# A change to a kernel

A Trainium2 kernel in raw Bass. Each change is traced through the code before it is run; then its result is given, and at the end why.

## The inputs

From the reference program:

~~~python
kernel_name = 'mk_adj_preln_d1_adj_256_38f256'
_drawn_inputs = setup_inputs
def setup_inputs(seed: int = 0):
    np.random.seed(seed)
    _w = jnp.asarray
    def _rec_inputs():
        import jax
        import jax.numpy as jnp
        _gk = jax.random.key(seed)
        x = -0.0005207 + 1.001 * jax.random.normal(jax.random.fold_in(_gk, 1), (8192, 256), jnp.float32)
        _w = (1.0 + jnp.arange(8192, dtype=jnp.float32)) ** -0.5
        _w = _w / _w.mean()
        _pij = jnp.clip(0.000488281 * _w[:, None] * _w[None, :], 0.0, 1.0)
        _a = jax.random.uniform(jax.random.fold_in(_gk, 2), (8192, 8192)) < _pij
        _a = jnp.logical_or(_a, jnp.eye(8192, dtype=bool))
        _af = _a.astype(jnp.float32)
        adj = _af
        return x, adj
    x, adj = _rec_inputs()
    def _L0_gnn_setup():
        import jax, jax.numpy as jnp
        import numpy as np
        N = 8192
        F = 256
        NEG_INF = -9000000000000000.0
        ALPHA = 0.2
        THRESH = 1e-06
        key = jax.random.key(seed)
        k1, k2, k3, k4 = jax.random.split(key, 4)
        x = jax.random.normal(k1, (N, F), jnp.float32)
        h0 = jax.random.normal(k2, (N, F), jnp.float32)
        limit = float(np.sqrt(6.0 / (2 * F + 1)) * 1.414)
        a = jax.random.uniform(k3, (2 * F, 1), jnp.float32, -limit, limit)
        temp = jnp.zeros((5,), jnp.float32)
        adj = jax.random.bernoulli(k4, 0.005, (N, N)).astype(jnp.float32)
        adj = jnp.maximum(adj, jnp.eye(N, dtype=jnp.float32))
        return {'x': x, 'h0': h0, 'a': a, 'temp': temp, 'adj': adj, 'l': 1}
    _L0_gnn_all = _L0_gnn_setup()
    _L0_gnn_in = {k: v for k, v in _L0_gnn_all.items() if k in ('h0', 'a', 'temp', )}
    del _L0_gnn_all
    return {
        "x": x,
        "adj": adj,
        "L0_gnn_h0": _L0_gnn_in["h0"],
        "L0_gnn_a": _L0_gnn_in["a"],
        "L0_gnn_temp": _L0_gnn_in["temp"],
    }
def setup_inputs(seed=0):
    import zlib
    import numpy as np
    out = dict(_drawn_inputs(seed))
    spreads = {'L0_gnn_temp': (0.0, 0.8)}
    factors = {}
    for name, (base, spread) in spreads.items():
        noise = np.random.default_rng([zlib.crc32(name.encode()), seed]).standard_normal(out[name].shape)
        drawn = base * np.exp(spread * noise) if base else spread * noise
        out[name] = jnp.asarray(drawn.astype(out[name].dtype))
    for name, factor in factors.items():
        out[name] = (out[name] * factor).astype(out[name].dtype)
    return out
~~~

## The kernel

This version passes the check below. Parts that the changes do not touch are left out, as marked.

~~~python
import concourse.bass as bass
from concourse import mybir
from contextlib import ExitStack
fp32 = mybir.dt.float32
i32 = mybir.dt.int32
bf16 = mybir.dt.bfloat16
ALU = mybir.AluOpType
ACT = mybir.ActivationFunctionType
AX = mybir.AxisListType
def adj_preln_kernel(nc, x, adj, h0, a, temp, out):
    N, F = x.shape
    P = 128
    NT = N // P
    AUG = F + 8
    COL_F2, COL_F1 = F, F + 1
# ... lines 16 to 20 left out
    CP = N // CW // 2
    K = 24
    KR = 16
    KG = 4
    RING = 4
    FW = 512
# ... lines 27 to 29 left out
    OUT = float(2 * N)
# ... lines 31 to 33 left out
    THRESH = 1e-6
    EPS = 1e-5
    ctx = ExitStack()
    with ctx:
        def sb(name, shape, dt=fp32):
            return ctx.enter_context(nc.sbuf_tensor(name, shape, dt))
        def pb(name, shape, dt=fp32):
            return ctx.enter_context(nc.psum_tensor(name, shape, dt))
        def sem(name):
            return ctx.enter_context(nc.semaphore(name))
        haug_d = nc.dram_tensor("haug_d", (N, AUG), fp32).ap()
        feat_d = nc.dram_tensor("feat_d", (N, F), fp32).ap()
# ... lines 46 to 49 left out
        a_row = sb("a_row", [P, 2 * F])
# ... lines 51 to 56 left out
        INVZ = sb("INVZ", [P, NT])
        ROWS = sb("ROWS", [P, NT])
        IDX = sb("IDX", [P, NT, KR], i32)
        JT = sb("JT", [P, NT], i32)
        WGT = sb("WGT", [P, NT, KR])
        ROWE = sb("ROWE", [P, NT])
# ... lines 63 to 76 left out
        X = R[:, 0:2 * GT * F].rearrange("p (u b f) -> p u b f", u=2, b=GT)
        HO = 2 * GT * F
# ... lines 79 to 83 left out
        FB = R[:, 6 * CW:6 * CW + 2 * CB * F].rearrange("p (u b f) -> p u b f", u=2, b=CB)
# ... lines 85 to 88 left out
        KS1, KC = KR + 1, KR + 2
        G = R[:, 0:2 * KS1 * AUG].rearrange("p (u k f) -> p u k f", u=2, k=KS1)
        KF = KS1 * F
        W2F = W2[:].rearrange("p u n -> p (u n)")
        RINGS = [(R[:] if v < 2 else W2F)[:, (v % 2) * KF:(v % 2 + 1) * KF].rearrange("p (k f) -> p k f", k=KS1) for v in range(RING)]
        XR, H0R, FR, OR = (W2F[:, 2 * KF + i * RING * F:2 * KF + (i + 1) * RING * F].rearrange("p (v f) -> p v f", v=RING) for i in range(4))
        RWR = W2F[:, 2 * KF + 4 * RING * F:2 * KF + 4 * RING * F + RING * P].rearrange("p (v e) -> p v e", v=RING)
        TR = W2F[:, 2 * KF + 4 * RING * F + RING * P:2 * KF + 4 * RING * F + RING * P + 2 * F].rearrange("p (u f) -> p u f", u=2)
        SG = sb("SG", [P, 2, N], bf16)
        FOLD = sb("FOLD", [P, NB, P], bf16)
        TRI = sb("TRI", [P, P], bf16)
        ONESB = sb("ONESB", [P, P], bf16)
        IOTAE = sb("IOTAE", [P, P])
        IOTA1 = sb("IOTA1", [P, P])
        NEGD = sb("NEGD", [P, KC])
        PIDX = sb("PIDX", [P, 1])
        ABOVE = sb("ABOVE", [P, 1])
        DEG = sb("DEG", [P, 2, 2])
        FOUND = sb("FOUND", [P, K])
        KI = sb("KI", [P, K], i32)
        CI = sb("CI", [P, K], i32)
        KS = sb("KS", [P, K], i32)
        CODE = sb("CODE", [P, K], i32)
        NCODE = sb("NCODE", [P, K], i32)
        LOW = sb("LOW", [P, K], i32)
        BITS = sb("BITS", [P, 2 * K])
        E9 = sb("E9", [P, 2, K], i32)
        TWO = sb("TWO", [P, K])
        JK = sb("JK", [P, 2, 2 * K])
        TOPR = sb("TOPR", [P, K])
        ONES_K = sb("ONES_K", [P, K])
# ... lines 120 to 125 stand in the diff
        RC = sb("RC", [P, KC], bf16)
        KE = sb("KE", [P, 2])
        VE = sb("VE", [P, 1])
        MASKD = sb("MASKD", [P, 2, KR])
        PENM = sb("PENM", [P, 2, K])
        IDT = sb("IDT", [P, RING], i32)
        IDR = sb("IDR", [P, RING, KR], i32)
        WSR = sb("WSR", [P, RING, KR])
        M24 = sb("M24", [P, K])
        U = sb("U", [P, KR])
        JNKW = sb("JNKW", [P, K])
        JNKV = sb("JNKV", [P, K])
        JNKD = sb("JNKD", [P, KS1])
        JNKP = sb("JNKP", [P, KC])
        ZB = sb("ZB", [P, P], bf16)
        IDS = sb("IDS", [P, 2, KR], i32)
        HTS = sb("HTS", [P, 2, AUG])
        FTS = sb("FTS", [P, 2, F])
        XHO = sb("XHO", [P, 3, 2, F])
        XTS, H0S, OTS = (XHO[:, i] for i in range(3))
        KB = XHO[:, 0:2].rearrange("p a b f -> p a (b f)")
        COLS = XHO[:, 2].rearrange("p a f -> p (a f)")[:, 0:FW // 2].bitcast(bf16)
# ... lines 148 to 161 left out
        jnk = SG[:].rearrange("p u w -> p (u w)")[:, 0:2 * GT * F].rearrange("p (b f) -> p b f", f=F)
# ... lines 163 to 166 left out
        T0 = sb("T0", [P, F])
        XT, H0T, OT, FT, T2 = XTS[:, 0], H0S[:, 0], OTS[:, 0], FTS[:, 0], FTS[:, 1]
        TP = [pb(f"TP{u}", [P, CW]) for u in range(2)]
        ACCS = [pb(f"ACC{u}", [P, 2 * F])[:, 0:F] for u in range(2)]
        ACC = ACCS[0]
        MISC = pb("MISC", [P, 4 * P])
        MOV = pb("MOV", [P, 4 * P])
        SUMS, SPR = TP[0][:, FW:FW + 2 * KC], TP[1][:, FW:FW + K + 2]
        SPW = MISC[:, 0:K]
        KP = [TP[u][:, 0:FW] for u in range(2)]
        class Steps:
            def __init__(self, eng, s, base, per):
                self.eng, self.s, self.base, self.per, self.k = eng, s, base, per, 0
            def mark(self, ins):
                self.k += 1
                ins.then_inc(self.s, 1)
            def need(self):
                self.eng.wait_ge(self.s, self.base + self.k)
            def __call__(self, ins):
                self.mark(ins)
                self.need()
            def end(self):
                assert self.k == self.per, self.k
# ... lines 190 to 213 left out
        with nc.Block() as block:
            @block.sync
            def _(sp):
                sp.dma_start(SELF[:], adj.rearrange("a b -> (a b)")[0:N * N:N + 1].rearrange("(t p) -> p t", p=P), allow_slow_non_contiguous=True).then_inc(diag_loaded, 16)
                sp.dma_start(a_row[:], a.rearrange("f one -> one f").broadcast_to([P, 2 * F])).then_inc(consts_loaded, 16)
                sp.dma_start(temp_b[:], temp.rearrange("(one k) -> one k", one=1).broadcast_to([P, 5])).then_inc(consts_loaded, 16)
                with sp.Fori(0, NG // 2) as q:
                    for u in range(2):
                        sp.wait_ge(x_free[u], q + 1)
                        sp.dma_start(X[:, u], x_g[bass.ds(2 * q + u, 1)].rearrange("g p b f -> (g p) b f")).then_inc(x_loaded[u], 16)
                for u in range(2):
                    for h in range(2):
                        sp.dma_start(W2[:, u, h * HALF:(h + 1) * HALF], adj[u * P:(u + 1) * P, h * HALF:(h + 1) * HALF]).then_inc(adj_loaded[u][h], 16)
                sp.wait_ge(f2_copied, 1)
                sp.dma_start(f2_d, f2t[:]).then_inc(f2_stored, 16)
                sp.wait_ge(f2_stored, 16)
            @block.gpsimd
            def _(pool):
                nc.gpsimd.memset(zeros[:], 0.0)
                nc.gpsimd.memset(H[:, :, :, F + 2:AUG], 0.0).then_inc(pads_set, 1)
                nc.gpsimd.memset(R[:, HO + 2 * GT * AUG:], 0.0)
                nc.gpsimd.memset(ONES_K[:], 1.0)
                nc.gpsimd.memset(ABOVE[:], -2.0 ** -27)
                nc.gpsimd.iota(KB[:, 0], pattern=[[1, FW]], base=-FW // 2, channel_multiplier=0, allow_small_or_imprecise_dtypes=True)
# ... lines 238 to 243 stand in the diff
                nc.gpsimd.memset(kcc[:], 0.0)
                nc.gpsimd.iota(NEGD[:], pattern=[[-1, KC]], base=0, channel_multiplier=0, allow_small_or_imprecise_dtypes=True)
                nc.gpsimd.iota(PIDX[:], pattern=[[0, 1]], base=-1, channel_multiplier=1, allow_small_or_imprecise_dtypes=True)
                nc.gpsimd.iota(ED[:, K:K + 1], pattern=[[0, 1]], base=1, channel_multiplier=1, allow_small_or_imprecise_dtypes=True)
                nc.gpsimd.iota(JSELF[:], pattern=[[P, NT]], base=127 * FW, channel_multiplier=1, allow_small_or_imprecise_dtypes=True).then_inc(tri_set, 1)
                pool.wait_ge(tri_set, 1)
                nc.gpsimd.memset(NEGD[:, 0:1], 2.0 ** 20)
                nc.gpsimd.affine_select(out=TRI[:], in_=TRI[:], compare_op=ALU.is_gt, fill=0.0, base=0,
                                        pattern=[[1, P]], channel_multiplier=-1)
                nc.gpsimd.iota(back[:], pattern=[[-1, NT]], base=NT, channel_multiplier=0, allow_small_or_imprecise_dtypes=True)
                nc.gpsimd.memset(ident[:], 0.0).then_inc(ident_made, 1)
                pool.wait_ge(ident_made, 1)
                nc.gpsimd.affine_select(out=ident[:], in_=ident[:], compare_op=ALU.not_equal, fill=1.0, base=0,
                                        pattern=[[-1, P]], channel_multiplier=1).then_inc(ident_made, 1)
                for u in range(2):
                    pool.sem_inc(h_free[u], 1)
                with pool.Fori(0, NG // 2) as q:
                    for u in range(2):
                        pool.wait_ge(h_done[u], q + 1)
                        pool.dma_start(haug_g[bass.ds(2 * q + u, 1)].rearrange("g p b f -> (g p) b f"), H[:, u]).then_inc(h_stored[u], 16)
                    for u in range(2):
                        pool.wait_ge(h_stored[u], 16 * q + 16)
                        pool.sem_inc(h_free[u], 1)
            @block.scalar
            def _(act):
                act.wait_ge(consts_loaded, 32)
                nc.scalar.activation(coe[:], temp_b[:], ACT.Exp, scale=-1.0).then_inc(exp_made, 1)
                for u in range(2):
                    act.sem_inc(x_free[u], 1)
                with act.Fori(0, NG // 2) as q:
                    for u in range(2):
# ... lines 275 to 278 left out
                        for b in range(GT):
                            ins = nc.scalar.activation(H[:, u, b, 0:F], X[:, u, b], ACT.Relu,
# ... lines 281 to 291 left out
            def _(dve):
                PER = 9
                dve.wait_ge(exp_made, 1)
                step = Steps(dve, prep_step, 0, 4)
# ... lines 296 to 306 left out
                with dve.Fori(0, NG // 2) as q:
                    for u in range(2):
                        step = Steps(dve, prep_step, 4 + (2 * q + u) * PER, PER)
# ... lines 310 to 314 left out
                        nc.vector.tensor_tensor(mv[:, 1], st[:, :, 1], st[:, :, 4], ALU.subtract)
                        step(nc.vector.tensor_tensor(mv[:, 2], st[:, :, 2], st[:, :, 5], ALU.add))
                        nc.vector.tensor_tensor(mv[:, 3], mv[:, 1], mv[:, 1], ALU.mult)
                        step(nc.vector.tensor_scalar(mv[:, 4], mv[:, 2], 1.0 / F, EPS, ALU.mult, ALU.add))
# ... lines 319 to 329 left out
                        for b in range(GT):
                            for k, (col, w) in enumerate(((COL_F1, a_row[:, 0:F]), (COL_F2, a_row[:, F:2 * F]))):
                                ins = nc.vector.scalar_tensor_tensor(jnk[:, 2 * b + k], H[:, u, b, 0:F], 1.0, w, ALU.mult, ALU.mult,
                                                                     accum_out=H[:, u, b, col:col + 1])
# ... lines 334 to 339 left out
                dve.wait_ge(diag_loaded, 16)
                step = Steps(dve, self_step, 0, 6)
                step.mark(nc.vector.tensor_scalar(SELF[:], SELF[:], 0.0, None, ALU.is_gt))
                step(nc.vector.tensor_tensor(SSELF[:], F1[:], F2[:], ALU.add))
                step(nc.vector.scalar_tensor_tensor(SSELF[:], SSELF[:], ALPHA, SSELF[:], ALU.mult, ALU.max))
                step(nc.vector.tensor_scalar(SELF2[:], SELF[:], 2 * NEG, -NEG, ALU.mult, ALU.add))
                step(nc.vector.tensor_tensor(SSELF[:], SSELF[:], SELF2[:], ALU.min))
                step(nc.vector.tensor_scalar(SELF2[:], SELF[:], 2.0, float(-N), ALU.mult, ALU.add))
                step.end()
        def feat_steps(step, acc, hrow, invz, rows, coef, t, ft):
            step(nc.vector.tensor_tensor(coef, one_m[:, 2:3], rows, ALU.subtract))
            step(nc.vector.tensor_scalar(t, hrow, coef, None, ALU.mult))
            step(nc.vector.scalar_tensor_tensor(t, acc, invz, t, ALU.mult, ALU.add))
            step(nc.vector.tensor_scalar(ft, t, -THRESH, THRESH, ALU.max, ALU.min))
            return nc.vector.tensor_tensor(ft, t, ft, ALU.subtract)
        sg_ready = [[sem(f"sg_ready{u}{h}") for h in range(2)] for u in range(2)]
        folded = sem("folded")
        keys_taken = [sem(f"keys_taken{u}") for u in range(2)]
        own_h_loaded = [sem(f"own_h_loaded{u}") for u in range(2)]
        counts_ready = sem("counts_ready")
        sums_made = sem("sums_made")
        ctl_ready = sem("ctl_ready")
        edges_ready = sem("edges_ready")
# ... lines 363 to 368 stand in the diff
        top_ready = sem("top_ready")
        w_made = sem("w_made")
        sums_ready = sem("sums_ready")
        w_spread = sem("w_spread")
        we_made = sem("we_made")
        rw_ready = sem("rw_ready")
        diag_ready = sem("diag_ready")
        prod_ready = sem("prod_ready")
        feat_made = sem("feat_made")
        feat_kept = [sem(f"feat_kept{u}") for u in range(2)]
        s1_step = sem("s1_step")
        s2_step = sem("s2_step")
        s3_step = sem("s3_step")
        def turns(eng, body, head, stop, last):
            for t in range(head):
                body(t, t // 2, t % 2, lambda l: 0 <= t - l < NT)
            with eng.Fori(head // 2, stop // 2) as q:
                for u in range(2):
                    body(2 * q + u, q, u, lambda l: True)
            for t in range(stop, last):
                body(t, t // 2, t % 2, lambda l: 0 <= t - l < NT)
        def earlier(t, q, u, l):
            return t - l, q - (l + 1 - u) // 2, (u + l) % 2
        def at_least(eng, s, v):
            if not (isinstance(v, int) and v <= 0):
                eng.wait_ge(s, v)
# ... lines 395 to 398 left out
        def gather_slots(pool, t, g, ids, table, w, arrived):
# ... lines 400 to 407 left out
            def some(k):
                for i in range(k, k + KG):
                    one(i)
                if k + KG < KR:
# ... lines 412 to 416 left out
        def gather_tail(pool, g, idt, table, w, arrived):
            pool.indirect_dma_start(out=g[:, KR, 0:w], out_offset=None, in_=table,
                                    in_offset=bass.IndirectOffsetOnAxis(ap=idt, axis=0),
                                    bounds_check=N - 1, oob_is_err=False).then_inc(arrived, 16)
        def each_slot(eng, t, do):
# ... lines 422 to 426 left out
                    eng.nop()
            def some(k):
                for i in range(k, k + KG):
                    one(i)
                if k + KG < KR:
                    with eng.If(slots > k + KG + 1):
                        some(k + KG)
                    with eng.Else():
                        eng.nop()
            some(0)
        def diagonals(act, t, u, weights, done):
            each_slot(act, t, lambda k: nc.scalar.mul(DG[:, u, k], ident[:], weights[:, k:k + 1]))
            act.drain().then_inc(done, 1)
        def products(pe, t, u, g, rw, done):
            nc.tensor.matmul(ACCS[u], ZB[:], COLS[:, 0:F], start=True, stop=False)
            each_slot(pe, t, lambda k: nc.tensor.matmul(ACCS[u], DG[:, u, k], g[:, k, 0:F], start=False, stop=False))
            nc.tensor.matmul(ACCS[u], rw, g[:, KR, 0:F], start=False, stop=True).then_inc(done, 1)
        def half(h):
            return slice(h * HALF, (h + 1) * HALF)
        with nc.Block() as block:
            @block.sync
            def _(sp):
# ... lines 449 to 459 stand in the diff
                            sp.wait_ge(sg_ready[u][h], q + 2)
                            sp.dma_start(W2[:, u, half(h)], adj[bass.ds(t * P + 4 * P, P), half(h)]).then_inc(adj_loaded[u][h], 16)
                for u in range(2):
                    for h in range(2):
                        sp.wait_ge(sg_ready[u][h], 1)
                        sp.dma_start(W2[:, u, half(h)], adj[(2 + u) * P:(3 + u) * P, half(h)]).then_inc(adj_loaded[u][h], 16)
                turns(sp, body, 4, NT - 4, NT + 4)
                for u in range(2):
                    sp.wait_ge(feat_kept[u], 16 * (NT // 2))
            @block.scalar
            def _(act):
                def signs(t, q, u):
                    at_least(act, keys_taken[u], q)
                    for h in range(2):
                        act.wait_ge(adj_loaded[u][h], 16 * q + 16)
                        nc.scalar.activation(SG[:, u, half(h)], W2[:, u, half(h)], ACT.Sign, scale=2.0 ** 100,
                                             bias=ABOVE[:], accum_out=DEG[:, u, h:h + 1]).then_inc(sg_ready[u][h], 1)
                def weights(t, q, u):
                    act.wait_ge(top_ready, t + 1)
                    nc.scalar.activation(WS[:, u], SCR[:, u], ACT.Exp, bias=msm[:, u, 1:2],
                                         accum_out=msm[:, u, 2:3]).then_inc(w_made, 1)
                    act.wait_ge(w_made, t + 1)
                    nc.scalar.activation(WQ[:], WS[:, u], ACT.Square, accum_out=msm[:, u, 3:4])
                    nc.scalar.copy(SW[:, bass.ds(t, 1)], WS[:, u, K:K + 1]).then_inc(sums_ready, 1)
                    nc.scalar.copy(WGT[:, bass.ds(t, 1)].rearrange("p a k -> p (a k)"), WS[:, u, 0:KR])
                    diagonals(act, t, u, WS[:, u], diag_ready)
                def body(t, q, u, live):
                    if live(2):
                        weights(*earlier(t, q, u, 2))
                    if live(-2):
                        signs(t + 2, q + 1, u)
                for u in range(2):
                    signs(u, 0, u)
                turns(act, body, 2, NT - 2, NT - 2)
                with act.Fori(NT // 2 - 2, NT // 2) as q:
                    for u in range(2):
                        weights(2 * q + u, q, u)
# ... lines 497 to 509 stand in the diff
                    at_least(pe, keys_taken[u], q)
                    nc.tensor.matmul(KP[u], FOLD[:, 0], COLS[:], start=True, stop=False)
                    for h in range(2):
                        pe.wait_ge(sg_ready[u][h], q + 1)
                        for b in range(h * NB // 2, (h + 1) * NB // 2):
                            ins = nc.tensor.matmul(KP[u], FOLD[:, b], SG[:, u, b * FW:(b + 1) * FW], start=False, stop=(b == NB - 1))
                    ins.then_inc(folded, 1)
# ... lines 517 to 522 stand in the diff
                    if live(-1):
                        fold(t + 1, q + u, 1 - u)
                    if live(2):
                        pe.wait_ge(w_made, tb + 1)
                        nc.tensor.matmul(SPW, RE[:, ub], WS[:, ub, 0:K], start=True, stop=True).then_inc(w_spread, 1)
                        pe.wait_ge(diag_ready, tb + 1)
                        pe.wait_ge(rw_ready, tb + 1)
                        products(pe, tb, ub, G[:, ub], RW[:, ub], prod_ready)
                    if live(0):
                        pe.wait_ge(counts_ready, t + 1)
                        nc.tensor.matmul(SUMS[:, 0:KC], ONESB[:], RC[:], start=True, stop=True)
                        nc.tensor.matmul(SUMS[:, KC:2 * KC], TRI[:], RC[:], start=True, stop=True).then_inc(sums_made, 1)
                        pe.wait_ge(edges_ready, t + 1)
                        nc.tensor.matmul(SPR, RE[:, u], ED[:], start=True, stop=True).then_inc(spread, 1)
                pe.sem_inc(prod_ready, 2)
                fold(0, 0, 0)
                turns(pe, body, 2, NT - 2, NT + 2)
            @block.vector
            def _(dve):
                IOTAK = IOTAE[:, 0:K]
                ts, tt, stt = nc.vector.tensor_scalar, nc.vector.tensor_tensor, nc.vector.scalar_tensor_tensor
                mx, swap = nc.vector.max, nc.vector.match_replace
                def body(t, q, u, live):
# ... lines 546 to 552 stand in the diff
                    deg, want, empty, n, neq, base, n_all, D, pre, left, end = (cnt[:, i:i + 1] for i in range(11))
                    invz, q_z, row, coef = (s[:, i:i + 1] for i in range(4, 8))
                    ke, kb = KE[:, u:u + 1], KE[:, ub:ub + 1]
                    scr = SCR[:, ub, 0:K]
                    if on:
                        dve.wait_ge(folded, t + 1)
                        A_.mark(tt(deg, DEG[:, u, 0:1], DEG[:, u, 1:2], ALU.add))
                    if on_b:
                        dve.wait_ge(gathered[ub], arrival_of(dve, tb))
                        ts(M24[:], IOTAK, kb, G[:, ub, KR, COL_F2:COL_F2 + 1], ALU.is_equal, ALU.mult)
                        tt(U[:], G[:, ub, 0:KR, COL_F2], MASKD[:, ub], ALU.mult).then_inc(parts_ready, 1)
                    if on:
                        A_.mark(mx(FOUND[:, 0:8], KP[u]))
                        A_.need()
                        tt(want, deg, SELF2[:, col], ALU.subtract)
                        swap(KB[:, 0], FOUND[:, 0:8], KP[u], EMPTY).then_inc(keys_taken[u], 1)
                        dve.wait_ge(keys_taken[u], q + 1)
                    if on_b:
                        dve.wait_ge(moved, tb + 1)
                        B_.mark(ts(scr, MOV[:, 0:K], F1[:, cb], None, ALU.add))
                    if on:
                        A_.mark(mx(FOUND[:, 8:16], KB[:, 0]))
                        A_.need()
                    if on_b:
                        B_.need()
                        B_.mark(stt(scr, scr, ALPHA, scr, ALU.mult, ALU.max))
                    if on:
                        A_.mark(swap(KB[:, 1], FOUND[:, 8:16], KB[:, 0], EMPTY))
                        A_.need()
                    if on_b:
                        B_.need()
                        ts(SCR[:, ub, K:K + 1], SSELF[:, cb], 0.0, None, ALU.add)
                        B_.mark(tt(scr, scr, PENM[:, ub], ALU.min))
                    if on:
                        A_.mark(mx(FOUND[:, 16:24], KB[:, 1]))
                        A_.need()
                    if on_b:
                        B_.need()
                        B_.mark(nc.vector.reduce_max(m[:, 0:1], SCR[:, ub], AX.X))
                    if on:
                        A_.mark(nc.vector.tensor_copy(KI[:], FOUND[:]))
                    if on_b:
                        B_.need()
                        nc.vector.tensor_scalar_mul(m[:, 1:2], m[:, 0:1], -1.0).then_inc(top_ready, 1)
                    if on:
                        A_.need()
                        ts(CI[:], KI[:], FW - 1, None, ALU.bitwise_and)
                        A_.mark(ts(KS[:], KI[:], 9, None, ALU.arith_shift_right))
                    if on_c:
                        dve.wait_ge(sums_ready, tc + 1)
                        C_.mark(nc.vector.reciprocal(invz, s[:, 2:3]))
                    if on:
                        A_.need()
                        ts(NCODE[:], KS[:], -1.0, -2.0 ** (NB - 1), ALU.mult, ALU.add)
                        ts(BITS[:, 0:K], KS[:], 2.0 ** (NB - 1), None, ALU.add)
                        A_.mark(ts(CODE[:], KS[:], 2.0 ** (NB - 1), None, ALU.add))
                    if on_c:
                        C_.need()
                        C_.mark(tt(q_z, s[:, 3:4], invz, ALU.mult))
                    if on:
                        A_.need()
                        A_.mark(tt(LOW[:], CODE[:], NCODE[:], ALU.bitwise_and))
                    if on_c:
                        C_.need()
                        C_.mark(stt(row, q_z, 0.5, invz, ALU.mult, ALU.mult))
                    if on:
                        A_.need()
                        A_.mark(nc.vector.tensor_copy(BITS[:, K:2 * K], LOW[:]))
# ... lines 621 to 628 stand in the diff
                                   ALU.logical_shift_right, ALU.logical_shift_left))
                    if on_c:
                        C_.need()
                        C_.mark(stt(coef, SW[:, cc], invz, coef, ALU.mult, ALU.add))
                    if on:
                        A_.need()
                        tt(TWO[:], E9[:, 1], E9[:, 0], ALU.is_lt)
                        tt(JK[:, 0, 0:K], E9[:, 0], CI[:], ALU.add)
                        A_.mark(tt(JK[:, 0, K:2 * K], E9[:, 1], CI[:], ALU.add))
                    if on_b:
                        dve.wait_ge(w_spread, tb + 1)
                        stt(JNKW[:], IOTAK, kb, SPW, ALU.is_equal, ALU.mult, accum_out=m[:, 8:9]).then_inc(we_made, 1)
                    if on:
                        A_.need()
# ... lines 643 to 649 stand in the diff
                        A_.mark(stt(JK[:, 0], JK[:, 0], JSELF[:, col], JK[:, 0], ALU.not_equal, ALU.mult))
                        A_.need()
# ... lines 652 to 678 stand in the diff
                        ts(empty, deg, float(-N), DENSE, ALU.is_equal, ALU.mult)
                        A_(mx(TOPR[:, 16:24], JK[:, 0]))
                        A_(ts(TOP[:], TOPR[:], J0, 0.0, ALU.subtract, ALU.max))
                        A_(stt(VAL[:], TOP[:], 0.0, ONES_K[:], ALU.is_gt, ALU.mult, accum_out=n))
                        stt(base, n, 1.0, empty, ALU.add, ALU.add)
                        A_(stt(neq, n, 2.0, want, ALU.mult, ALU.not_equal))
                        A_.mark(stt(n_all, neq, DENSE, base, ALU.mult, ALU.add))
                        A_.mark(stt(ED[:, 0:K], TOP[:], 1.0 + OUT, VAL[:], ALU.subtract, ALU.mult))
                        A_.need()
# ... lines 688 to 694 stand in the diff
                        A_.mark(stt(JNKP[:], IOTAE[:, 0:KC], D, SUMS[:, KC:2 * KC], ALU.is_equal, ALU.mult, accum_out=pre))
                        ts(FLG[0:1, col], SUMS[0:1, KS1:KC], float(P), None, ALU.is_gt)
                        A_.mark(ts(left, n_all, D, 0.0, ALU.subtract, ALU.max))
                        A_.need()
                        dve.sem_inc(ctl_ready, 1)
                        A_.mark(ts(AGE[:], IOTAE[:], pre, None, ALU.is_ge))
                        A_.mark(tt(end, pre, left, ALU.add))
                        A_.mark(tt(ED[:, K + 1:K + 2], pre, D, ALU.subtract))
                        A_.need()
                        stt(RE[:, u], IOTAE[:], end, AGE[:], ALU.is_lt, ALU.mult).then_inc(edges_ready, 1)
                        A_.mark(stt(kcc[:, u:u + 1], D[0:1], 16.0, kcc[:, u:u + 1], ALU.mult, ALU.add))
                        ts(MASKD[:, u], IOTA1[:, 0:KR], D, None, ALU.is_lt)
                        A_.need()
# ... lines 708 to 724 stand in the diff
                step(ts(lkey[:, 1], CTL[:, :, 0], 16.0, None, ALU.mult))
                for r in range(1, NT // RING):
                    step(tt(lkey[:, 1, RING * r:RING * r + RING], lkey[:, 1, RING * r:RING * r + RING],
                            lkey[:, 1, RING * (r - 1):RING * r], ALU.add))
                nc.vector.tensor_copy(ARR[:], lkey[:, 1])
                step(stt(lkey[:, 0], FLG[:], 0.0, ONE_R[:], ALU.is_gt, ALU.mult, accum_out=ksm[:, 3:4]))
                nc.vector.tensor_copy(COUNT[:], ksm[:, 3:4])
                step(tt(lkey[:, 1], lkey[:, 0], back[:], ALU.mult))
                for i in range(NT // 8):
                    a_, b_ = 1 - i % 2, i % 2
                    step(mx(lkey[:, 2, 8 * i:8 * i + 8], lkey[:, a_]))
                    step(swap(lkey[:, b_], lkey[:, 2, 8 * i:8 * i + 8], lkey[:, a_], 0.0))
                step(ts(lkey[:, 0], lkey[:, 2], -1.0, float(NT), ALU.mult, ALU.add))
                ts(LIST[:], lkey[:, 0], float(NT - 1), None, ALU.min)
                step.end()
        f2b_loaded = sem("f2b_loaded")
        a_loaded = sem("a_loaded")
        a_free = sem("a_free")
        hb_loaded = [sem(f"hb_loaded{u}") for u in range(2)]
        mm_done = [sem(f"mm_done{u}") for u in range(2)]
        sc_ready = [sem(f"sc_ready{u}") for u in range(2)]
        sc_free = [sem(f"sc_free{u}") for u in range(2)]
# ... lines 747 to 773 left out
        with nc.Block() as block:
# ... lines 775 to 789 left out
            def _(act):
                act.wait_ge(f2b_loaded, 16)
                act.sem_inc(a_free, 1)
# ... lines 793 to 813 left out
            def _(dve):
                for u in range(2):
                    dve.sem_inc(sc_free[u], 1)
                    dve.sem_inc(pt_free[u], 1)
                dve.sem_inc(acc_free, 1)
                dve.sem_inc(feat_free, 1)
                def body(n):
                    d = tile_of(dve, n)
                    with dve.Fori(0, CP) as c2:
                        for u in range(2):
                            dve.wait_ge(a_loaded, 32 * n + 32)
                            cc = n * CP + c2
                            step = Steps(dve, att_step, (cc * 2 + u) * 3, 3)
                            Ac = A[:, bass.ds((2 * c2 + u) * CW, CW)]
                            step(nc.vector.tensor_scalar(Ac, Ac, 0.0, 2 * NEG, ALU.is_gt, ALU.mult))
                            dve.wait_ge(sc_ready[u], cc + 1)
                            step(nc.vector.scalar_tensor_tensor(SC[:, u], SC[:, u], ALPHA, SC[:, u], ALU.mult, ALU.max))
                            step(nc.vector.scalar_tensor_tensor(Ac, Ac, -NEG, SC[:, u], ALU.add, ALU.min))
                            dve.sem_inc(sc_free[u], 1)
                            step.end()
                    step = Steps(dve, d_step, n * 11, 11)
                    step(nc.vector.reduce_max(dsm[:, 0:1], A, AX.X))
                    nc.vector.tensor_scalar_mul(dsm[:, 1:2], dsm[:, 0:1], -1.0).then_inc(max_ready, 1)
                    with dve.Fori(0, CP) as c2:
                        for u in range(2):
                            cc = n * CP + c2
                            dve.wait_ge(pt_free[u], cc + 1)
                            dve.wait_ge(tp_done[u], cc + 2)
# ... lines 842 to 849 left out
                    nc.vector.tensor_copy(INVZ[:, bass.ds(d, 1)], dsm[:, 3:4])
                    step(nc.vector.tensor_copy(ROWS[:, bass.ds(d, 1)], dsm[:, 6:7]))
                    dve.wait_ge(acc_ready, n + 1)
                    last = feat_steps(step, ACC, HT[:, 0:F], dsm[:, 3:4], dsm[:, 6:7], dsm[:, 7:8], T0[:], FT)
                    last.then_inc(feat_ready, 1)
                    dve.wait_ge(feat_ready, n + 1)
                    dve.sem_inc(acc_free, 1)
# ... lines 857 to 859 left out
            def _(pool):
                def body(n):
                    d = tile_of(pool, n)
                    with pool.Fori(0, CP) as c2:
                        for u in range(2):
                            cc = n * CP + c2
                            pool.wait_ge(pt_ready[u], cc + 1)
                            pool.dma_start(pt_d[bass.ds(n, 1), :, bass.ds((2 * c2 + u) * CW, CW)].rearrange("n p c -> (n p) c"),
                                           PT[:, u]).then_inc(pt_stored[u], 16)
                            pool.wait_ge(pt_stored[u], cc * 16 + 16)
                            pool.wait_ge(mm_done[u], cc + 2)
                            pool.sem_inc(pt_free[u], 1)
# ... lines 872 to 874 left out
                    pool.sem_inc(feat_free, 1)
                each_dense(pool, body)
            @block.tensor
            def _(pe):
                for u in range(2):
                    pe.sem_inc(mm_done[u], 1)
                    pe.sem_inc(tp_done[u], 1)
                def body(n):
                    pe.wait_ge(acc_free, n + 1)
                    nc.tensor.matmul(ACC, zeros[:], a_row[:, 0:F], start=True, stop=False)
                    with pe.Fori(0, CP) as c2:
                        for u in range(2):
                            cc = n * CP + c2
                            pe.wait_ge(pc_ready[u], cc + 1)
# ... lines 889 to 891 left out
                            pe.wait_ge(pt_ready[u], cc + 1)
                            pe.wait_ge(hb_loaded[u], 16 * cc + 16)
                            for b in range(CB):
                                ins = nc.tensor.matmul(ACC, PT[:, u, b * P:(b + 1) * P], HB[:, u, b, 0:F], start=False, stop=False)
                            ins.then_inc(mm_done[u], 1)
                    nc.tensor.matmul(ACC, zeros[:], a_row[:, 0:F], start=False, stop=True).then_inc(acc_ready, 1)
                each_dense(pe, body)
        def out_steps(step, acc, xr, fr, h0r, invz, rows, s, t, o, products=None):
            step(nc.vector.scalar_tensor_tensor(s[:, 0:1], rows, coe[:, 1:2], one_c0[:, 0:1], ALU.mult, ALU.add))
            step(nc.vector.tensor_tensor(s[:, 1:2], s[:, 0:1], coe[:, 3:4], ALU.mult))
            step(nc.vector.tensor_tensor(s[:, 1:2], coe[:, 1:2], s[:, 1:2], ALU.subtract))
            step(nc.vector.tensor_tensor(s[:, 1:2], s[:, 1:2], invz, ALU.mult))
# ... lines 904 to 928 left out
        with nc.Block() as block:
# ... lines 930 to 952 left out
            def _(pool):
                def body(t, r, v, live):
                    pool.wait_ge(staged, t + 1)
                    gather_slots(pool, t, RINGS[v], IDR[:, v], feat_d, F, gathered2[v])
                    gather_tail(pool, RINGS[v], IDT[:, v:v + 1], feat_d, F, gathered2[v])
                ring_turns(pool, body, 0, 0)
            @block.tensor
            def _(pe):
# ... lines 961 to 965 left out
                pe.sem_inc(prod2_ready, RING)
                ring_turns(pe, body, 0, 0)
            @block.vector
            def _(dve):
                step = Steps(dve, coefs_made, 0, 5)
                step(nc.vector.tensor_scalar(S0A[:], ROWS[:], coe[:, 1:2], one_c0[:, 0:1], ALU.mult, ALU.add))
                step(nc.vector.tensor_scalar(S1A[:], S0A[:], coe[:, 3:4], -1.0, ALU.mult, ALU.mult))
                step(nc.vector.scalar_tensor_tensor(S1A[:], S1A[:], coe[:, 1:2], INVZ[:], ALU.add, ALU.mult))
# ... lines 974 to 976 left out
                def stage(t, v):
                    dve.wait_ge(prod2_ready, t - 3 + RING)
                    nc.vector.tensor_scalar(RWR[:, v], IOTA1[:], ROWE[:, bass.ds(t, 1)], WE[:, bass.ds(t, 1)], ALU.is_equal, ALU.mult)
                    nc.vector.tensor_copy(IDR[:, v], IDX[:, bass.ds(t, 1)].rearrange("p a k -> p (a k)"))
                    nc.vector.tensor_copy(IDT[:, v:v + 1], JT[:, bass.ds(t, 1)])
                    nc.vector.tensor_copy(WSR[:, v], WGT[:, bass.ds(t, 1)].rearrange("p a k -> p (a k)")).then_inc(staged, 1)
                def finish(t, r, v):
                    step = Steps(dve, s4_step, t * 2, 2)
# ... lines 985 to 987 left out
                    at_least(dve, out_kept[v], 16 * r)
                    dve.wait_ge(prod2_ready, t + 1 + RING)
                    step.need()
                    nc.vector.scalar_tensor_tensor(OR[:, v], ACCS[v % 2], S1A[:, bass.ds(t, 1)], TR[:, v % 2], ALU.mult, ALU.add).then_inc(out_made, 1)
# ... lines 992 to 997 left out
                dve.sem_inc(out_made, RING)
# ... lines 999 to 1008 left out
        with nc.Block() as block:
# ... lines 1010 to 1024 left out
            def _(pe):
                for u in range(2):
                    pe.sem_inc(p2_used[u], 1)
                def body(n):
                    pe.wait_ge(acc2_free, n + 1)
                    nc.tensor.matmul(ACC, zeros[:], a_row[:, 0:F], start=True, stop=False)
                    with pe.Fori(0, CP) as c2:
                        for u in range(2):
                            cc = n * CP + c2
                            pe.wait_ge(p2_loaded[u], 32 * cc + 32)
# ... lines 1035 to 1037 left out
                    nc.tensor.matmul(ACC, zeros[:], a_row[:, 0:F], start=False, stop=True).then_inc(acc2_ready, 1)
                each_dense(pe, body)
            @block.vector
            def _(dve):
                dve.sem_inc(acc2_free, 1)
                dve.sem_inc(own_free, 1)
                def body(n):
                    d = tile_of(dve, n)
                    step = Steps(dve, e_step, n * 7, 7)
                    nc.vector.tensor_copy(dsm[:, 3:4], INVZ[:, bass.ds(d, 1)])
                    step(nc.vector.tensor_copy(dsm[:, 6:7], ROWS[:, bass.ds(d, 1)]))
                    dve.wait_ge(own_loaded, 48 * n + 48)
                    dve.wait_ge(acc2_ready, n + 1)
                    last = out_steps(step, ACC, XT, T2, H0T, dsm[:, 3:4], dsm[:, 6:7], dsm[:, 8:10], T0[:], OT)
                    last.then_inc(out_ready, 1)
                    dve.wait_ge(out_ready, n + 1)
                    dve.sem_inc(acc2_free, 1)
# ... lines 1055 to 1057 left out
            def _(pool):
                def body(n):
# ... lines 1060 to 1063 left out
                    pool.sem_inc(own_free, 1)
# ... lines 1065 to 1084 left out
~~~

## The check

Each version is built for the chip and then run in the instruction-level simulator with its race detector on. The run must end, and the outputs must be finite and agree with the reference within bounds. A version can fail by a data race, a semaphore race, a deadlock, NaN or inf, wrong values, a read of memory that it has not written, or a refusal by the build. The simulator fills memory that was never written with NaN and refuses most reads of bytes that still belong to an earlier tile.

## Change 1, to the kernel above

~~~diff
--- before.py
+++ after.py
@@ -120,6 +120,8 @@
         DG = sb("DG", [P, 2, KR, P])
         RE = sb("RE", [P, 2, P])
         RT = sb("RT", [P, 2, P])
+        RO = sb("RO", [P, 2])
+        TT = sb("TT", [P, 2, F])
         RW = sb("RW", [P, 2, P])
         AGE = sb("AGE", [P, P])
         ED = sb("ED", [P, K + 2])
@@ -238,6 +240,7 @@
                 nc.gpsimd.memset(ONE_R[:], 1.0)
                 nc.gpsimd.memset(ONESB[:], 1.0)
                 nc.gpsimd.memset(ZB[:], 0.0)
+                nc.gpsimd.memset(TT[:], 0.0)
                 nc.gpsimd.memset(TRI[:], 1.0)
                 nc.gpsimd.iota(IOTAE[:], pattern=[[1, P]], base=0, channel_multiplier=0, allow_small_or_imprecise_dtypes=True)
                 nc.gpsimd.iota(IOTA1[:], pattern=[[1, P]], base=1, channel_multiplier=0, allow_small_or_imprecise_dtypes=True)
@@ -363,6 +366,9 @@
         spread = sem("spread")
         tail_ready = sem("tail_ready")
         tail_begun = sem("tail_begun")
+        rt_ready = sem("rt_ready")
+        t_ready = sem("t_ready")
+        clipped = sem("clipped")
         gathered = [sem(f"gathered{u}") for u in range(2)]
         parts_ready = sem("parts_ready")
         moved = sem("moved")
@@ -449,11 +455,11 @@
                 def body(t, q, u, live):
                     if live(2):
                         ts, qs, us = earlier(t, q, u, 2)
-                        at_least(sp, feat_made, ts - 1)
+                        sp.wait_ge(feat_made, ts + 2)
                         sp.dma_start(HTS[:, us], haug_d[bass.ds(ts * P, P), :]).then_inc(own_h_loaded[us], 16)
                     if live(4):
                         ts, qs, us = earlier(t, q, u, 4)
-                        sp.wait_ge(feat_made, ts + 1)
+                        sp.wait_ge(feat_made, ts + 4)
                         sp.dma_start(feat_d[bass.ds(ts * P, P), :], FTS[:, us]).then_inc(feat_kept[us], 16)
                     if live(-4):
                         for h in range(2):
@@ -497,13 +503,27 @@
             @block.gpsimd
             def _(pool):
                 def body(t, q, u, live):
+                    shrink(t, 1 - u)
                     pool.wait_ge(ctl_ready, t + 1)
                     pool.wait_ge(prod_ready, t + 1)
+                    pool.sem_inc(tail_begun, 1)
+                    nc.gpsimd.tensor_copy(IDX[:, bass.ds(t, 1)].rearrange("p a k -> p (a k)"), IDS[:, u])
                     gather_slots(pool, t, G[:, u], IDS[:, u], haug_d, AUG, gathered[u])
                     pool.wait_ge(tail_ready, t + 1)
                     pool.sem_inc(tail_begun, 1)
+                    nc.gpsimd.tensor_copy(JT[:, bass.ds(t, 1)], IDT[:, u:u + 1])
+                    nc.gpsimd.tensor_copy(ROWE[:, bass.ds(t, 1)], RO[:, u:u + 1])
                     gather_tail(pool, G[:, u], IDT[:, u:u + 1], haug_d, AUG, gathered[u])
+                    nc.gpsimd.tensor_scalar(RT[:, u], IOTA1[:], RO[:, u:u + 1], None, ALU.is_equal).then_inc(rt_ready, 1)
+                def shrink(t, uc):
+                    pool.wait_ge(t_ready, t + 1)
+                    pool.sem_inc(tail_begun, 1)
+                    nc.gpsimd.tensor_scalar(FTS[:, uc], TT[:, uc], -THRESH, THRESH, ALU.max, ALU.min).then_inc(clipped, 1)
+                    pool.wait_ge(clipped, t + 1)
+                    nc.gpsimd.tensor_tensor(FTS[:, uc], TT[:, uc], FTS[:, uc], ALU.subtract).then_inc(feat_made, 1)
                 turns(pool, body, 0, NT, NT)
+                for t in range(NT, NT + 3):
+                    shrink(t, (t + 1) % 2)
             @block.tensor
             def _(pe):
                 def fold(t, q, u):
@@ -517,6 +537,7 @@
                 def body(t, q, u, live):
                     tb, qb, ub = earlier(t, q, u, 2)
                     if live(2):
+                        pe.wait_ge(rt_ready, tb + 1)
                         pe.wait_ge(parts_ready, tb + 1)
                         nc.tensor.matmul(MOV[:, 0:K], RT[:, ub], M24[:], start=True, stop=False)
                         nc.tensor.matmul(MOV[:, 0:KR], ident[:], U[:], start=False, stop=True).then_inc(moved, 1)
@@ -546,7 +567,7 @@
                     on, on_b, on_c = (live(l) for l in (0, 2, 3))
                     tb, qb, ub = earlier(t, q, u, 2)
                     tc, qc, uc = earlier(t, q, u, 3)
-                    A_, B_, C_ = (Steps(dve, s_, t_ * n_, n_) for s_, t_, n_ in ((s1_step, t, 35), (s2_step, tb, 4), (s3_step, tc, 8)))
+                    A_, B_, C_ = (Steps(dve, s_, t_ * n_, n_) for s_, t_, n_ in ((s1_step, t, 35), (s2_step, tb, 4), (s3_step, tc, 6)))
                     m, s = msm[:, ub], msm[:, uc]
                     col = bass.ds(t, 1)
                     cb, cc = bass.ds(tb, 1), bass.ds(tc, 1)
@@ -621,8 +642,6 @@
                     if on_c:
                         C_.need()
                         C_.mark(tt(coef, one_m[:, 2:3], row, ALU.subtract))
-                        nc.vector.tensor_copy(INVZ[:, cc], invz)
-                        nc.vector.tensor_copy(ROWS[:, cc], row)
                     if on:
                         A_.need()
                         A_.mark(ts(E9[:].rearrange("p a k -> p (a k)"), BITS[:].bitcast(i32), 23, 9,
@@ -643,7 +662,7 @@
                         A_.mark(tt(JK[:, 0, K:2 * K], JK[:, 0, K:2 * K], TWO[:], ALU.mult))
                     if on_b:
                         dve.wait_ge(we_made, tb + 1)
-                        ts(RW[:, ub], IOTA1[:], ROWE[:, cb], m[:, 8:9], ALU.is_equal, ALU.mult).then_inc(rw_ready, 1)
+                        ts(RW[:, ub], IOTA1[:], RO[:, ub:ub + 1], m[:, 8:9], ALU.is_equal, ALU.mult).then_inc(rw_ready, 1)
                         nc.vector.tensor_copy(WE[:, cb], m[:, 8:9])
                     if on:
                         A_.need()
@@ -652,27 +671,26 @@
                     if on_c:
                         C_.need()
                         dve.wait_ge(own_h_loaded[uc], 16 * qc + 16)
-                        C_.mark(ts(T0[:], HTS[:, uc, 0:F], coef, None, ALU.mult))
+                        at_least(dve, feat_made, tc + 2)
+                        C_.mark(ts(TT[:, uc], HTS[:, uc, 0:F], coef, None, ALU.mult))
                     if on:
                         A_.mark(mx(TOPR[:, 0:8], JK[:, 0]))
                         A_.need()
                     if on_c:
                         C_.need()
                         dve.wait_ge(prod_ready, tc + 3)
-                        C_.mark(stt(T0[:], ACCS[uc], invz, T0[:], ALU.mult, ALU.add))
+                        at_least(dve, feat_kept[uc], 16 * qc)
+                        stt(TT[:, uc], ACCS[uc], invz, TT[:, uc], ALU.mult, ALU.add).then_inc(t_ready, 1)
                     if on:
                         A_.mark(swap(JK[:, 1], TOPR[:, 0:8], JK[:, 0], 0.0))
                         A_.need()
                     if on_c:
-                        C_.need()
-                        at_least(dve, feat_kept[uc], 16 * qc)
-                        C_.mark(ts(FTS[:, uc], T0[:], -THRESH, THRESH, ALU.max, ALU.min))
+                        ts(ROWS[:, cc], row, 0.0, None, ALU.add)
                     if on:
                         A_.mark(mx(TOPR[:, 8:16], JK[:, 1]))
                         A_.need()
                     if on_c:
-                        C_.need()
-                        tt(FTS[:, uc], T0[:], FTS[:, uc], ALU.subtract).then_inc(feat_made, 1)
+                        ts(INVZ[:, cc], invz, 0.0, None, ALU.add)
                     if on:
                         A_.mark(swap(JK[:, 0], TOPR[:, 8:16], JK[:, 1], 0.0))
                         A_.need()
@@ -688,7 +706,6 @@
                         ts(RC[:], NEGD[:], n_all, 0.0, ALU.add, ALU.max).then_inc(counts_ready, 1)
                         ts(PENM[:, u], VAL[:], 2 * NEG, -NEG, ALU.mult, ALU.add)
                         ts(IDS[:, u], ED[:, 0:KR], OUT, None, ALU.add)
-                        ts(IDX[:, col].rearrange("p a k -> p (a k)"), ED[:, 0:KR], OUT, None, ALU.add)
                         dve.wait_ge(sums_made, t + 1)
                         A_(stt(JNKD[:], SUMS[:, 0:KS1], float(P), ONES_K[:, 0:KS1], ALU.is_gt, ALU.mult, accum_out=D))
                         A_.mark(ts(CTL[0:1, col, 0], D[0:1], 0.0, None, ALU.add))
@@ -708,17 +725,16 @@
                         ts(CTL[0:1, col, 1], kcc[:, u:u + 1], 0.0, None, ALU.add)
                         dve.wait_ge(spread, t + 1)
                         A_.mark(ts(ke, SPR[:, K + 1:K + 2], -1.0, PIDX[:], ALU.mult, ALU.add))
-                        A_.mark(ts(ROWE[:, col], SPR[:, K:K + 1], 0.0, None, ALU.add))
+                        A_.mark(ts(RO[:, u:u + 1], SPR[:, K:K + 1], 0.0, None, ALU.add))
                         A_.need()
                         A_(stt(JNKV[:], IOTAK, ke, SPR[:, 0:K], ALU.is_equal, ALU.mult, accum_out=VE[:]))
                         ts(IDT[:, u:u + 1], VE[:], OUT, None, ALU.add).then_inc(tail_ready, 1)
-                        ts(JT[:, col], VE[:], OUT, None, ALU.add)
-                        ts(RT[:, u], IOTA1[:], ROWE[:, col], None, ALU.is_equal)
                         A_.end()
                     if on_b:
                         B_.end()
                     if on_c:
                         C_.end()
+                dve.sem_inc(t_ready, 3)
                 turns(dve, body, 4, NT, NT + 3)
                 list_step = sem("list_step")
                 step = Steps(dve, list_step, 0, 3 + 2 * (NT // 8) + NT // RING)
~~~

### Trace

1. The diff, in order.
 - New SBUF: `RO` [P,2] and `TT` [P,2,F].
 - `TT` gets a Pool memset in the first block.
 - New semaphores: `rt_ready`, `t_ready`, `clipped`.
 - SP waits on `feat_made` move to ts+2 (load into `HTS`) and ts+4 (store from `FTS`).
 - Pool gains `shrink`, copies into `IDX`, `JT`, `ROWE`, the `RT` compare, extra `tail_begun` increments, and three closing `shrink` calls.
 - PE waits on `rt_ready`.
 - DVE's C chain is resized from 8 to 6. `RW` reads `RO`, `T0` becomes `TT`, the clip and subtract leave DVE, and the `INVZ`/`ROWS` writes move. The `IDX`, `JT` and `RT` writes go, `ROWE` becomes `RO`, and `t_ready` is preset by 3.

2. Step counts. C marks are: reciprocal, q_z, row, the subtract into coef, the stt into coef, and the product into `TT`. That is 6, and `C_.end()` asserts 6. The stt into `TT` now increments `t_ready` and is unmarked. A marks: `ROWE` to `RO` keeps its mark, and the removed `IDX`, `JT` and `RT` writes were unmarked, so 35 stands.

3. Does `t_ready` match `shrink`? DVE starts with 3. Tile tc is handled in DVE body t = tc+3 and raises the value to tc+4 = t+1. `shrink(t, 1 - u)` waits for t+1. Trips t=0,1,2 pass on the preset alone. At t=3, u=1, the buffer is 0, which is tile 0's uc=(1+3)%2=0. At t=30 tile 27 uses buffer 1, and 1-u with u=0 gives 1. The tail t=64,65,66 uses (t+1)%2 = 1,0,1 for tiles 61,62,63. All increments come from DVE alone, so no foreign increment can satisfy the wait.

4. Do the three early trips touch unwritten bytes? They read `TT[:,1]`, `TT[:,0]`, `TT[:,1]`. `memset(TT[:], 0.0)` stands in the first block, which ends before this one starts. It comes before the `tri_set` increment, also on Pool. They write zeros to `FTS`, and no store takes them: the first store, tile 0, waits for `feat_made` 4, which is reached by `shrink(3)`.

5. `feat_made` counts. `shrink(t)` brings it to t+1, so tile k is done at k+4. The store waits ts+4: exact. The load into `HTS[:, us]` for ts must follow the read by tile ts-2, done at ts+2: exact. For ts=0 and 1 the values 2 and 3 come from early trips. The last store, ts=63, waits for 67, and the Pool makes 64+3=67 increments.

6. `TT` reuse. DVE writes `TT[:, uc]` for tile tc after `at_least(dve, feat_made, tc + 2)`, the value after tile tc-2 was shrunk. For tc=0, 2 covers `shrink(1)`, the early reader of buffer 0. For tc=1, 3 covers `shrink(2)` on buffer 1. The second write, in place, follows `C_.need()`, so the product has landed.

7. `FTS` reuse. The Pool overwrites `FTS[:, uc]` while a store may read it. DVE holds `at_least(dve, feat_kept[uc], 16 * qc)` before the stt that increments `t_ready`, and the Pool waits on that. For tc=2, qc=1, the value 16 is tile 0's full store. Inside `shrink`, the subtract reads the clip result, and `wait_ge(clipped, t + 1)` lies between. Early trip 2 rewrites buffer 1 after trip 0's subtract. The wait for `clipped` 2 in trip 1 lies between them, each core handles its own partitions in FIFO order, and the values are the same zeros.

8. Could the earlier place of `shrink` hang? Pool body t first needs DVE body t's C part. That part needs `prod_ready` tc+3 (PE body t-1), `own_h_loaded` for t-3 (SP body t-1, wanting `feat_made` t-1, from Pool body t-2), and `feat_made` t-1. DVE's B part needs the gather of t-2, also from Pool body t-2. None needs Pool body t. At t=3, SP body 2 waits for 2, given by Pool body 1. SP's adj waits in body t-2 ask for `sg_ready` of tile t, produced by ACT body t-2 after keys of tile t-2. No cycle appears. At the end, `shrink(64)` waits for DVE body 64, which needs gathers only up to tile 62.

9. `RO`. DVE writes it, waits through `A_.need()`, then writes `IDT` with `tail_ready`; the Pool waits `tail_ready` t+1 before both reads. The next DVE write of the same column is at body t+2. The Pool's last read is the `RT` compare, with `rt_ready`; PE waits `rt_ready` tb+1 before the `MOV` matmuls, and DVE in body t+2 waits `moved` tb+1 early. So the overwrite is ordered. The `RW` read of `RO[:, ub]` in body t+2 comes on DVE before that overwrite, with ub equal to u, so the value is tile t's.

10. `IDX` and `JT` copies. `IDS` is written before `sums_made` is awaited, and later marked DVE steps complete before `ctl_ready`, so the copy sees it. Both copies precede the `RT` compare in the Pool's FIFO. The Trainium skill's GPSIMD page says a semaphore-carrying instruction completes only when all eight cores have finished; each core works in order on its own partitions, so `rt_ready` covers the copies. The DVE rewrites of `IDS` and `IDT` at t+2 come after `moved`. The readers of `IDX`, `JT`, `ROWE` shown are in later blocks, and `ROWE` is no longer read inside this one.

11. `RT`. The Pool writes `RT[:, u]` in body t while PE may read tile t-2's copy. PE's read ends with `moved` t-1, DVE body t waits for it, and `tail_ready` t+1 comes at the end of that body. Ordered. PE's read of the new one is held by `pe.wait_ge(rt_ready, tb + 1)`.

12. `ACCS[uc]`. The next opening matmul on this bank is for tile tc+2, in PE body t+1, behind `rw_ready` from DVE body t+1, after the stt. The moved `ROWS` and `INVZ` writes read `row` and `invz` after earlier `need` calls; the next writer of those columns is DVE two turns on.

13. Legality. All new Pool operands lie in SBUF: `TT`, `FTS`, `RO`, `IOTA1`, `RT`, `IDS`, `IDT`, `IDX`, `JT`, `ROWE`. Int32 copies carry indices below 2^24. The clip and subtract are the same fp32 arithmetic. Growth is 2056 bytes per partition; the total cannot be formed from the printed lines, nor can the count of semaphores. No printed line waits on `tail_begun`; the body of `gather_slots` is left out.

14. Weighing. No fault is found. The riskiest access is DVE's rewrite of `RO`, `IDS` and `IDT` against the Pool's copies; it is closed by `pe.wait_ge(rt_ready, tb + 1)` together with `dve.wait_ge(moved, tb + 1)`. Residual risk lies in the unseen totals. The version is expected to pass.

Verdict before the run: it passes the check (chance of passing: 87 in 100).

### Result

The version passed the check. It also gave the right result on a Trainium2 chip.

## Why change 1 passed

A near version read memory that it had not written, or went out of bounds:

~~~text
RuntimeError: Attempt to read data for sbuf tensor TT (id: 62) accessed memory that's uninitialized
~~~

From that version to this one:

~~~diff
--- before.py
+++ after.py
@@ -241,4 +241,5 @@
                 nc.gpsimd.memset(ONESB[:], 1.0)
                 nc.gpsimd.memset(ZB[:], 0.0)
+                nc.gpsimd.memset(TT[:], 0.0)
                 nc.gpsimd.memset(TRI[:], 1.0)
                 nc.gpsimd.iota(IOTAE[:], pattern=[[1, P]], base=0, channel_multiplier=0, allow_small_or_imprecise_dtypes=True)
~~~

The new Pool routine `shrink` reads `TT` before any tile has been computed. `dve.sem_inc(t_ready, 3)` lets the trips t=0, 1 and 2 through `pool.wait_ge(t_ready, t + 1)`, and they read `TT[:, 1]`, `TT[:, 0]` and `TT[:, 1]`. The first DVE writes to `TT` come only with tile 0, in DVE body 3. What makes these reads legal is `nc.gpsimd.memset(TT[:], 0.0)` in the first block, which fills both halves.

The near version differs by that line alone. Its message names `TT` and says the memory is uninitialized. The message does not name the reader; it is likely the clip `nc.gpsimd.tensor_scalar(FTS[:, uc], TT[:, uc], -THRESH, THRESH, ALU.max, ALU.min)` in `shrink(0, 1)`.

The zeros reach no output. They only fill `FTS` while `feat_made` counts to 3, and the first store of `FTS` waits for `feat_made` 4, which `shrink(3)` supplies with tile 0's result. The rule that a never-written read fails comes from the stated check and the message; the early reads come from the code.

The trace in hindsight. The forecast was right. Step 4 decided it: it listed the three early reads of `TT`, named the memset that covers them, and showed that no store takes the zeros. Recounting gives 6 C marks, `t_ready` at tc+4 after tile tc, a final store at `feat_made` 67, and 2056 bytes of growth. Step 14 named the rewrite of `RO`, `IDS` and `IDT` as the riskiest access; the near run points instead at the read that step 4 had closed. Step 13 left the space total, the semaphore count and the unseen body of `gather_slots` open; the pass settles these for the build and the check, and the right result on the chip was reported separately.

To carry over. When a pipeline stage moves to another engine and its semaphore is preset so that the first trips run without data, list the buffer half each early trip reads and find the write that precedes it. Then check that the first consumer's wait value skips those trips' results.
